# A change to a kernel

A Trainium2 kernel in raw Bass. Each change is traced through the code before it is run; then its result is given, and at the end why.

## The inputs

From the reference program:

~~~python
kernel_name = 'mk_adaln_d1_jaxref_r8_268de6'
~~~

The reference program's inputs, by name, type and shape:

~~~text
L0_attn_x: float32 [4, 512, 128]
L0_attn_norm_w: float32 [128]
L0_attn_in_w: float32 [512, 128]
L0_attn_in_b: float32 [512]
L0_attn_dwa_k: float32 [256, 1, 4]
L0_attn_dwa_b: float32 [256]
L0_attn_A: float32 [256, 16]
L0_attn_Bm: float32 [16, 256]
L0_attn_sym_k: float32 [256, 1, 9]
L0_attn_sym_b: float32 [256]
L0_attn_pw_w: float32 [256, 256]
L0_attn_pw_b: float32 [256]
L0_attn_ha_w: float32 [128, 256]
L0_attn_ha_b: float32 [128]
L0_attn_hb_w: float32 [128, 256]
L0_attn_hb_b: float32 [128]
L0_attn_fuse_w: float32 [256, 256]
L0_attn_fuse_b: float32 [256]
L0_attn_out_w: float32 [128, 256]
L0_attn_out_b: float32 [128]
L0_ffn_router_w: float32 [160, 128]
L0_ffn_expert_bias: float32 [160]
L0_ffn_w_gate: float32 [160, 64, 128]
L0_ffn_w_down: float32 [160, 128, 64]
L0_ffn_w_gate_shared: float32 [64, 128]
L0_ffn_w_down_shared: float32 [128, 64]
L0_c: float32 [4, 128]
L0_wmod: float32 [128, 768]
~~~

## The kernel

This version passes the check below. Parts that the changes do not touch are left out, as marked.

~~~python
from contextlib import ExitStack
import concourse.bass as bass
from concourse import mybir
F32 = mybir.dt.float32
F16 = mybir.dt.float16
ALU = mybir.AluOpType
ACT = mybir.ActivationFunctionType
AX = mybir.AxisListType
P = 128
B, L, D = 4, 512, 128
DI = 2 * D
ML = DI // P
DS, DC = 16, 4
KS = 9
PADL = KS // 2
NT = L // P
E, TOPK, INTER = 160, 8, 64
ROUTED_SCALE = 2.5
PAIRS = E // 2
WS = 16.0
ES = 64.0
CS = 16.0
YS = CS * ES
DUOS = PAIRS // 2
ALL = B * DUOS
HOLD = 2
LAG = 4
SRING = 4
GRING = 3
CRING = 4
AHEAD = 3
WCOLS = 1024
# ... lines 33 to 38 stand in the diff
V = {}
_at = 0
for _n, _w in (("norm_w", 1), ("in_b", 4), ("dwa_b", ML), ("sym_b", ML), ("pw_b", ML),
               ("ha_b", 1), ("hb_b", 1), ("dwa_k", ML * DC), ("sym_k", ML * KS), ("A", ML * DS), ("BmT", ML * DS),
               ("cT", B)):
    V[_n] = (_at, _w)
    _at += _w
NV = _at
M = {}
# ... lines 48 to 51 left out
    _at += _w
NM = _at
C = {}
_at = 0
for _n, _w in (("id", P), ("ones2", P), ("isym", L)):
# ... lines 57 to 82 stand in the diff
    att(0, "square")
    setup(3)
    att(0, "rms")
    setup(4)
    att(0, "hi")
    att(0, "low")
# ... lines 89 to 117 stand in the diff
    att(0, "ya1")
    setup(8)
    att(1, "square")
    att(1, "rms")
    att(0, "yb0")
    att(0, "yb1")
    att(0, "gy0")
    att(0, "gy1")
    att(1, "hi")
    att(1, "low")
    att(0, "o0")
    att(0, "o1")
    att(1, "turn")
    att(0, "x2")
# ... lines 132 to 158 stand in the diff
    att(0, "sum")
    att(1, "silu0")
    att(0, "cT")
# ... lines 162 to 181 stand in the diff
        duo(ALL + d)
    end(B - 1)
def build(nc, x, vecs, mats, wmod_d, outT_d, consts, rows, frow_d, symT, rsgT, sdT, idf_c, w_d, out):
    rowd = nc.dram_tensor("rows_mod", (1, (B - 1) * MODC), F32, kind="Internal").ap()
    cd = nc.dram_tensor("combine", (B, E, L), F32, kind="Internal").ap()
    with ExitStack() as ctx:
# ... lines 188 to 191 left out
        bank = [ctx.enter_context(nc.psum_tensor(f"bank{i}", [P, 512], F32)) for i in range(8)]
        TB, A1, A2, A3, A4, U0, U1, Y = bank
        TBh = TB[:].bitcast(F16)
        U = (U0, U1)
        w32 = sb("w32", [P, (PIECES + SHIFT) * WCOLS])
# ... lines 197 to 199 left out
        idf = sb("idf", [P, P])
# ... lines 201 to 205 left out
        wc_h, wc_l = sb("wc_h", [P, KS * DI], F16), sb("wc_l", [P, KS * DI], F16)
# ... lines 207 to 214 left out
        wo = sb("wo", [P, ML, D])
# ... lines 216 to 220 left out
        inb2, nws = sb("inb2", [P, ML]), sb("nws", [P, 1])
# ... lines 222 to 224 left out
        res = sb("res", [P, B * NT, D])
        t1, h = sb("t1", [P, NT, D]), sb("h", [P, NT, D])
        h0 = sb("h0", [P, NT, D])
        hr_h, hr_l = sb("hr_h", [P, NT, D], F16), sb("hr_l", [P, NT, D], F16)
        hnT = sb("hnT", [P, 2, L + 2 * PADL], F16)
        attw = sb("attw", [P, KS * DI])
        s32 = attw[:, 0:1024].rearrange("p (m l) -> p m l", m=ML)
        gate = attw[:, 1024:2048].rearrange("p (m l) -> p m l", m=ML)
# ... lines 233 to 236 left out
        pr, key, cw = (sb(n, [P, NT, E]) for n in ("pr", "key", "cw"))
# ... lines 238 to 242 left out
        ve, rstd, nb, mhalf, eps5 = (sb(n, [P, B * NT]) for n in ("ve", "rstd", "nb", "mhalf", "eps5"))
        ms, mse, rms, ve2, rstd2, nb2, eps6 = (sb(n, [P, NT]) for n in ("ms", "mse", "rms", "ve2", "rstd2", "nb2", "eps6"))
# ... lines 245 to 266 left out
        def v(name, i=0, n=1):
            at = V[name][0] + i
            return vec[:, at:at + n]
        def m(name, i=0, n=None):
            at, w = M[name]
            return mat[:, at + i:at + (w if n is None else i + n)]
        def k(name, rows=P):
            at, w = C[name]
# ... lines 275 to 286 left out
        ld_w = [sem(f"ld_w{i}") for i in range(PIECES)]
# ... lines 288 to 293 left out
        def modr(c, j, n=NT):
            return mod[:, c:c + 1, j * D:(j + 1) * D].broadcast_to([P, n, D])
        def staged(i):
            return w32[:, (i + SHIFT) * WCOLS:(i + SHIFT + 1) * WCOLS]
        def high(i, at=0, n=WCOLS):
            return w16[:, i * 2 * WCOLS + at:i * 2 * WCOLS + at + n]
        def low(i, at=0, n=WCOLS):
            return w16[:, (i * 2 + 1) * WCOLS + at:(i * 2 + 1) * WCOLS + at + n]
        def pair(J, q, kind):
# ... lines 303 to 310 stand in the diff
        @block.sync
        def _(sp):
            sp.dma_start(vec[:], vecs).then_inc(s["ld_vec"], 16)
            xv = x.rearrange("b (n p) d -> b p n d", p=P)
            def load_chunk(c):
                sp.dma_start(res[:, c * NT:(c + 1) * NT], xv[c]).then_inc(s[f"x_in{c}"], 16)
            load_chunk(0)
            sp.dma_start(wmod, wmod_d).then_inc(s["ld_wmod"], 16)
            sp.dma_start(mat[:, 0:NM], mats).then_inc(s["ld_mat"], 16)
            sp.dma_start(symr, symT.broadcast_to([P, KS * DI])).then_inc(s["ld_sym"], 16)
            sp.dma_start(idf[:], idf_c).then_inc(s["ld_idf"], 16)
            sp.dma_start(cst[:], consts).then_inc(s["ld_cst"], 16)
            sp.dma_start(outT[:], outT_d.rearrange("p (m d) -> p m d", m=ML)).then_inc(s["ld_outT"], 16)
            sp.dma_start(brow[:], rows.broadcast_to([P, E + D])).then_inc(s["ld_rows"], 16)
            sp.dma_start(frow, frow_d).then_inc(s["ld_frow"], 16)
            for c in range(1, B):
# ... lines 327 to 341 stand in the diff
                    sp.wait_ge(s["c_out"], 32 * (c + 1))
                if J >= CRING:
                    sp.wait_ge(s["gm"], J - CRING + 1)
                else:
                    sp.wait_ge(s["fold3"], 1)
                    sp.wait_ge(s["fold2"], 1)
                    sp.wait_ge(s["wb_ps"], 1)
                of = cd[c, 4 * d:4 * d + 4, :].rearrange("(h q) t -> h (q t)", h=2).rearrange("(o h) k -> o h k", o=1)
                sp.dma_start(cr[J % CRING], of.broadcast_to([INTER, 2, 2 * L]))\
                    .then_inc(ld_c[J % CRING], 16)
            def att(c, n):
                if n == "zmv":
                    if c:
                        sp.wait_ge(s["y_ps"], 2 * c)
                    else:
                        sp.wait_ge(s["zs_zero"], 1)
                        sp.wait_ge(s["zs_one"], 1)
                    sp.wait_ge(s["zh_set"], c + 1)
                    sp.wait_ge(s["zl_set"], c + 1)
                    for q in range(DC):
                        w = slice(32 * q, 32 * q + DS)
                        sp.dma_start(zs[w], zp[w, :, q:q + L]).then_inc(s["z_mv"], 16)
                elif n == "c_out":
                    sp.wait_ge(s["cT_set"], 2 * c + 1)
                    sp.dma_start(cd[c, 0:P, :], cT0[:]).then_inc(s["c_out"], 16)
                    sp.wait_ge(s["cT_set"], 2 * c + 2)
                    sp.dma_start(cd[c, P:E, :], cT1[:]).then_inc(s["c_out"], 16)
            def duo(J):
                if J == 0:
                    for i in range(AHEAD):
                        load(i)
                if J + AHEAD < ALL:
                    load(J + AHEAD)
# ... lines 375 to 381 stand in the diff
            g = nc.gpsimd
            g.memset(hnT[:, :, 0:PADL], 0.0).then_inc(s["pads"], 1)
            g.memset(hnT[:, :, PADL + L:], 0.0).then_inc(s["pads"], 1)
            g.memset(mhalf[:], -0.5).then_inc(s["eps_set"], 1)
            g.memset(eps5[:], 1e-5).then_inc(s["eps_set"], 1)
            g.memset(eps6[:], 1e-6).then_inc(s["eps_set"], 1)
            pool.wait_ge(s["eps_set"], 3)
            def setup(n):
                if n == 1:
                    pool.wait_ge(s["pool_zero"], 1)
                    g.memset(onec[:, DS:DS + 1], 1.0).then_inc(s["one_set"], 1)
                    pool.wait_ge(s["ld_vec"], 16)
                    for mm in range(ML):
                        for q in range(DC):
                            g.tensor_copy(bm4[:, mm, 32 * q:32 * q + DS], v("BmT", mm * DS, DS))
                        for q in (0, 32):
                            g.tensor_scalar(scol[:, mm, q:q + KS], v("sym_k", mm * KS, KS), v("in_b", ML + mm), None,
                                            ALU.mult)
                            g.tensor_copy(scol[:, mm, q + KS:q + KS + 1], v("sym_b", mm))
                        last = g.tensor_copy(a1[:, mm, 32:32 + DS], v("A", mm * DS, DS))
                    last.then_inc(s["bm_set"], 1)
                elif n == 2:
                    g.memset(zp[:, :, 0:1], 0.0).then_inc(s["pads"], 1)
                    g.memset(zp[:, :, L + 1:], 0.0).then_inc(s["pads"], 1)
                    g.memset(zs[:], 0.0).then_inc(s["zs_zero"], 1)
                    pool.wait_ge(s["zs_zero"], 1)
                    g.memset(zs[0:32, 0], WS).then_inc(s["zs_one"], 1)
            def att(c, n):
                if n == "stat":
                    w = slice(c * NT, (B if c else 1) * NT)
                    pool.wait_ge(s["aggr"], c + 1)
                    g.tensor_tensor(ve[:, w], mv[:, w, 1], eps5[:, w], ALU.add).then_inc(s["ve_set"], 1)
                    pool.wait_ge(s["ve_set"], c + 1)
                    g.tensor_tensor(rstd[:, w], ve[:, w], mhalf[:, w], ALU.pow).then_inc(s["rstd_set"], 1)
                elif n == "rms":
                    pool.wait_ge(s["sq_set"], c + 1)
                    g.tensor_tensor(mse[:], ms[:], eps6[:], ALU.add).then_inc(s["mse_set"], 1)
                    pool.wait_ge(s["mse_set"], c + 1)
                    g.tensor_tensor(rms[:], mse[:], mhalf[:, 0:NT], ALU.pow).then_inc(s["rms_set"], 1)
                elif n == "rstd2":
                    pool.wait_ge(s["aggr2"], c + 1)
                    g.tensor_tensor(ve2[:], mv2[:, :, 1], eps5[:, 0:NT], ALU.add).then_inc(s["ve2_set"], 1)
                    pool.wait_ge(s["ve2_set"], c + 1)
                    g.tensor_tensor(rstd2[:], ve2[:], mhalf[:, 0:NT], ALU.pow).then_inc(s["rstd2_set"], 1)
            walk(setup, att, nothing, nothing, nothing)
        @block.scalar
        def _(act):
# ... lines 429 to 438 left out
            def setup(n):
                if n == 0:
                    act.wait_ge(s["ld_vec"], 16)
                    a(scb, v("cT", 0, B).rearrange("p (b o) -> p b o", o=1).broadcast_to([P, B, P]), ACT.Silu)\
                        .then_inc(s["scb_set"], 1)
                    act.wait_ge(s["pool_zero"], 1)
                    for mm in range(ML):
                        for q in range(DC):
                            last = a(ak[:, mm, 32 * q:32 * q + DS], v("A", mm * DS, DS), ACT.Identity,
                                     scale=v("dwa_k", mm * DC + q))
                    last.then_inc(s["ak_set"], 1)
                    rows_of(0)
                elif n == 2:
                    act.wait_ge(s["row_ps"], 1)
                    a(row4[:, 0:512], A1[0:B], ACT.Copy)
                    a(row4[:, 512:MODC], A2[0:B, 0:MODC - 512], ACT.Copy).then_inc(s["row_half"], 1)
                elif n == 4:
                    taps_hi(0)
                    taps_hi(1)
                elif n == 5:
                    taps_hi(2)
                    act.wait_ge(s["sc_ps"], 1)
                    a(rsym[0:32], A3[0:32, 0:DI], ACT.Copy, scale=ES)
                    a(tmp_h[32:64, 0], A3[32:64, 0:DI], ACT.Copy, scale=ES).then_inc(s["sc_hi"], 1)
                    act.wait_ge(s["winf_set"], 2)
                    a(win_h[:], winf[:, 0:DI], ACT.Copy).then_inc(s["win_hi"], 1)
                    act.wait_ge(s["nws_set"], 2)
                    act.wait_ge(s["fold2"], 1)
                    a(wz_h[:], A4[:, 0:P], ACT.Identity, scale=nws[:, 0:1]).then_inc(s["wz_hi"], 1)
                elif n == 7:
                    act.wait_ge(s["fold3"], 1)
                    a(waf_h[:], Y[:, 0:DI], ACT.Copy, scale=ES / WS).then_inc(s["waf_hi"], 1)
                    act.wait_ge(s["wb_ps"], 1)
                    a(wb[:].rearrange("p m o -> p (m o)"), TB[:], ACT.Copy, scale=ES).then_inc(s["wb_set"], 1)
                elif n == 8:
                    act.wait_ge(s["ld_rows"], 16)
                    a(rrtr[0:32], ebias[0:32], ACT.Copy, scale=ES)
                    a(tmp_h[32:64, 2, 0:E], ebias[32:64], ACT.Copy, scale=ES).then_inc(s["rr_set"], 1)
                    act.wait_ge(s["ld_rsg"], 16)
                    a(rsg_h[:], rsg[:], ACT.Copy, scale=ES).then_inc(s["rsg_hi"], 1)
                    act.wait_ge(s["ld_sd"], 16)
                    a(sdw[:], sdf[:], ACT.Copy, scale=YS).then_inc(s["sdw_set"], 1)
            def piece(i0, i1):
                for i in range(i0, i1):
                    act.wait_ge(ld_w[i], 16)
                    if i >= SHIFT:
# ... lines 485 to 498 stand in the diff
                    if c:
                        act.wait_ge(s["hnT_ps"], c)
                    for t in range(NT):
                        last = a(hr_h[:, t, :], h[:, t, :], ACT.Square, scale=D ** -0.5, accum_out=ms[:, t:t + 1])
                    last.then_inc(s["sq_set"], 1)
                elif n == "hi":
                    act.wait_ge(s["rms_set"], c + 1)
                    for t in range(NT):
                        a(hr_h[:, t, :], h[:, t, :], ACT.Identity, scale=rms[:, t:t + 1]).then_inc(s["hr_hi"], 1)
                elif n == "zh":
# ... lines 509 to 514 left out
                    a(zp[:, 0, 1:L + 1], A4[:], ACT.Identity, bias=zb[:, 0:1]).then_inc(s["zh_set"], 1)
                elif n == "hnT":
# ... lines 517 to 520 left out
                    a(hnT[:, :, PADL:PADL + L], TBh.rearrange("p (a l) -> p a l", a=2), ACT.Copy)\
                        .then_inc(s["hnT_set"], 1)
                elif n in ("silu0", "silu1"):
                    q = int(n[4])
                    if c:
# ... lines 526 to 545 stand in the diff
                elif n == "xh":
                    b = c % 2
                    act.wait_ge(s["h2T_ps"], c + 1)
                    if c >= 2:
                        act.wait_ge(s["up_ps"], 2 * DUOS * (c - 1))
                    a(x_h[b][:], TB[:], ACT.Copy).then_inc(s["xh_set"], 1)
                elif n == "prob":
                    if c:
                        act.wait_ge(s["cw_set"], c)
                    for q in range(2):
                        act.wait_ge(s["lg_ps"], 2 * c + q + 1)
                        a(pr[:, 2 * q:2 * q + 2, :], (A4, A3)[q][:, 0:2 * E].rearrange("p (n e) -> p n e", n=2),
                          ACT.Sigmoid, scale=1.0 / ES).then_inc(s["pr_set"], 1)
                elif n == "ss":
# ... lines 560 to 562 left out
                    a(ss32[:], TB[0:INTER, :], ACT.Silu, scale=1.0 / ES).then_inc(s["ss_set"], 1)
                elif n == "cT_sb":
                    if c:
                        act.wait_ge(s["c_out"], 32 * c)
                    act.wait_ge(s["cT_ps"], 2 * c + 1)
                    a(cT0[:], A4[:], ACT.Copy).then_inc(s["cT_set"], 1)
                    act.wait_ge(s["cT_ps"], 2 * c + 2)
                    a(cT1[:], A3[0:E - P, :], ACT.Copy).then_inc(s["cT_set"], 1)
            def duo(J):
                def silu(q):
                    act.wait_ge(s["up_ps"], 2 * J + q + 1)
                    a(sr[J % SRING][:, q * L:(q + 1) * L], U[q][:], ACT.Silu, scale=1.0 / ES).then_inc(s["s_done"], 1)
                if J < ALL:
                    if J >= SRING:
                        act.wait_ge(s["lo_set"], J - SRING + 1)
# ... lines 578 to 586 stand in the diff
                    if n >= GRING:
                        act.wait_ge(s["dn_ps"], n - GRING + 1)
                    elif n == 0:
                        act.wait_ge(s["row_ps"], 1)
                        act.wait_ge(s["rr_set"], 2)
# ... lines 592 to 594 left out
            def evict(c):
                act.wait_ge(s["dn_ps"], (c + 1) * DUOS)
                act.wait_ge(s["gb_set"], 4)
                if c:
                    act.wait_ge(s["yT_ps"], c)
                a(yT[:], Y[:], ACT.Identity, scale=gbc[:, c:c + 1]).then_inc(s["y_set"], 1)
            def end(c):
# ... lines 602 to 605 left out
        def _(dve):
            e = nc.vector
            def gains(rw, mag, sgn, done):
                e.tensor_scalar(rw[:, 1, :], rw[:, 1, :], 1.0, None, ALU.add).then_inc(done, 1)
                e.tensor_scalar(rw[:, 4, :], rw[:, 4, :], 1.0, None, ALU.add).then_inc(done, 1)
                e.tensor_scalar(sgn, rw[:, 2, :], 0.0, 2.0, ALU.is_ge, ALU.mult).then_inc(done, 1)
                dve.wait_ge(done, 3)
                e.scalar_tensor_tensor(out=mag, in0=sgn, scalar=-1.0, in1=rw[:, 2, :], op0=ALU.add, op1=ALU.mult)\
                    .then_inc(done, 1)
                dve.wait_ge(done, 4)
                e.tensor_scalar(mag, mag, 0.25, None, ALU.max).then_inc(done, 1)
                dve.wait_ge(done, 5)
                e.scalar_tensor_tensor(out=rw[:, 2, :], in0=sgn, scalar=-1.0, in1=mag, op0=ALU.add, op1=ALU.mult)\
                    .then_inc(done, 1)
            def taps(q):
                return slice(q * KS * DI // SYMQ, (q + 1) * KS * DI // SYMQ)
            def sym(q):
                w = symr[:, taps(q)].rearrange("p (t o) -> p t o", o=DI)
                e.tensor_tensor(w, w, over(winf[:, DI:], KS // SYMQ), ALU.mult).then_inc(s["sym_set"], 1)
# ... lines 625 to 628 left out
            def setup(n):
# ... lines 630 to 685 left out
            def gates():
                dve.wait_ge(s["gb_ps"], 1)
                e.tensor_scalar(gbs[:], TB[:, 0:B], 0.0, 2.0, ALU.is_ge, ALU.mult).then_inc(s["gb_set"], 1)
# ... lines 689 to 692 left out
                e.tensor_scalar(gbm[:], gbm[:], 0.25, 1.0 / YS, ALU.max, ALU.mult).then_inc(s["gb_set"], 1)
# ... lines 694 to 701 left out
            def att(c, n):
                tiles = slice(c * NT, c * NT + NT)
                xc = res[:, tiles, :]
                if n == "stat":
                    all_ = range(c, B if c else 1)
                    w = slice(c * NT, (all_[-1] + 1) * NT)
                    for i in all_:
                        dve.wait_ge(s[f"x_in{i}"], 16)
                        for t in range(i * NT, i * NT + NT):
                            last = e.bn_stats(st[:, t, :], res[:, t, :])
# ... lines 712 to 715 left out
                    last.then_inc(s["aggr"], 1)
                elif n == "nb":
                    w = slice(c * NT, (B if c else 1) * NT)
                    dve.wait_ge(s["rstd_set"], c + 1)
                    e.scalar_tensor_tensor(out=nb[:, w], in0=mv[:, w, 0], scalar=-1.0, in1=rstd[:, w], op0=ALU.mult,
# ... lines 721 to 741 stand in the diff
                    e.tensor_tensor(xc, t1[:], xc, ALU.add).then_inc(s["gx_set"], 1)
                    dve.wait_ge(s["gx_set"], c + 1)
                    dve.wait_ge(s["gob_set"], c + 1)
                    e.tensor_tensor(xc, over(gob[:], NT), xc, ALU.add).then_inc(s["base_set"], 1)
                elif n == "low":
                    if c:
                        dve.wait_ge(s["hnT_ps"], c)
                    for t in range(NT):
                        dve.wait_ge(s["hr_hi"], c * NT + t + 1)
                        last = e.scalar_tensor_tensor(out=hr_l[:, t, :], in0=h[:, t, :], scalar=rms[:, t:t + 1],
                                                      in1=hr_h[:, t, :], op0=ALU.mult, op1=ALU.subtract)
                    last.then_inc(s["hr_lo"], 1)
                elif n == "wo":
# ... lines 755 to 758 left out
                    e.scalar_tensor_tensor(out=wo[:], in0=outT[:], scalar=0.5 / ES, in1=modr(c, 2, ML),
                                           op0=ALU.mult, op1=ALU.mult).then_inc(s["wo_set"], 1)
                    dve.wait_ge(s["ld_rows"], 16)
                    if c:
                        dve.wait_ge(s["base_set"], c)
                    e.tensor_tensor(gob[:], outb, mod[:, c, 2 * D:3 * D], ALU.mult).then_inc(s["gob_set"], 1)
                elif n == "zl":
# ... lines 766 to 768 left out
                    e.scalar_tensor_tensor(out=zp[:, 1, 1:L + 1], in0=A4[:], scalar=zb[:, 0:1], in1=zp[:, 0, 1:L + 1],
                                           op0=ALU.add, op1=ALU.subtract).then_inc(s["zl_set"], 1)
                elif n in ("gy0", "gy1"):
                    q = int(n[2])
                    dve.wait_ge(s["gate_set"], c * ML + q + 1)
                    dve.wait_ge(s["y_ps"], c * ML + q + 1)
                    e.scalar_tensor_tensor(out=gate[:, q, :], in0=gate[:, q, :], scalar=1.0, in1=(A1, A2)[q][:],
                                           op0=ALU.add, op1=ALU.mult).then_inc(s["gy_set"], 1)
                elif n == "x2":
                    dve.wait_ge(s["o_ps"], 2 * c + 2)
                    dve.wait_ge(s["base_set"], c + 1)
                    e.tensor_tensor(xc, A3[:].rearrange("p (n d) -> p n d", d=D), xc, ALU.add).then_inc(s["x2_set"], 1)
                elif n == "bn":
                    dve.wait_ge(s["x2_set"], c + 1)
                    for t in range(NT):
                        last = e.bn_stats(st2[:, t, :], res[:, c * NT + t, :])
                    last.then_inc(s["stats2"], 1)
                    dve.wait_ge(s["stats2"], c + 1)
# ... lines 787 to 809 stand in the diff
                    if c >= 2:
                        dve.wait_ge(s["up_ps"], 2 * DUOS * (c - 1))
                    e.tensor_tensor(x_l[b][:], TB[:], x_h[b][:], ALU.subtract).then_inc(s["xl_set"], 1)
                elif n == "max":
                    if c == 0:
# ... lines 815 to 819 left out
                elif n == "swap":
# ... lines 821 to 824 left out
                elif n == "cw":
# ... lines 826 to 830 left out
                    e.tensor_reduce(sm[:], mx[:], AX.X, ALU.add).then_inc(s["sm_set"], 1)
                elif n == "sum":
                    dve.wait_ge(s["sm_set"], c + 1)
                    e.tensor_scalar(sme[:], sm[:], 1e-9, 1.0 / (ROUTED_SCALE * CS), ALU.add, ALU.mult).then_inc(s["sme_set"], 1)
# ... lines 835 to 838 left out
                    e.tensor_tensor(cw[:], cw[:], bc(rs[:], E), ALU.mult).then_inc(s["cn_set"], 1)
            def duo(J):
# ... lines 841 to 848 left out
            def end(c):
# ... lines 850 to 859 left out
        def _(pe):
            mm = nc.tensor.matmul
            turn = nc.tensor.transpose
            def split(dst, lhs, rhs, start=True, stop=True):
                (lh, ll), (rh, rl) = lhs, rhs
                mm(dst, lh, rh, start=start, stop=False)
                mm(dst, ll, rh, start=False, stop=False)
                return mm(dst, lh, rl, start=False, stop=stop)
# ... lines 868 to 870 left out
            def setup(n):
                if n == 0:
                    pe.wait_ge(s["ld_wmod"], 16)
                    pe.wait_ge(s["scb_set"], 1)
                    rows_of(0)
                    mm(TB[:, 0:B], wmod[:, MODC:], scb[:, :, 0]).then_inc(s["gb_ps"], 1)
                    mm(A1[0:B, :], scb[:, :, 0], wmod[:, 0:512])
                    mm(A2[0:B, 0:MODC - 512], scb[:, :, 0], wmod[:, 512:MODC]).then_inc(s["row_ps"], 1)
                elif n == 2:
                    pe.wait_ge(s["ld_mat"], 16)
                    pe.wait_ge(s["bm_set"], 1)
                    for q in range(ML):
                        mm(Y[:, 0:P], m("haT", q * P, P), bm4[:, q, :], start=(q == 0), stop=(q == ML - 1))
                    for q in range(ML):
                        mm(Y[:, P:P + DI], m("hbT", q * P, P), m("pw", q * DI, DI), start=(q == 0), stop=(q == ML - 1))
                    for q in range(ML):
                        last = mm(Y[:, 384:385], m("hbT", q * P, P), v("pw_b", q), start=(q == 0), stop=(q == ML - 1))
                    last.then_inc(s["fold1"], 1)
                    pe.wait_ge(s["ak_set"], 1)
                    for q in range(ML):
                        mm(A4[:, 0:P], m("inv", q * D, D), ak[:, q, :], start=(q == 0), stop=(q == ML - 1))
                    for q in range(ML):
                        mm(A4[:, P:P + 1], ak[:, q, :], v("in_b", ML + q), start=(q == 0), stop=False)
                    for q in range(ML):
                        last = mm(A4[:, P:P + 1], a1[:, q, :], v("dwa_b", q), start=False, stop=(q == ML - 1))
                    last.then_inc(s["fold2"], 1)
                    pe.wait_ge(s["ld_idf"], 16)
                    for q in range(ML):
                        last = turn(A3[0:64, q * P:(q + 1) * P], scol[:, q, :], idf[:])
                    last.then_inc(s["sc_ps"], 1)
                elif n == 6:
                    pe.wait_ge(s["fold1_sb"], 1)
                    pe.wait_ge(s["one_set"], 1)
                    pe.wait_ge(s["ld_frow"], 16)
                    mm(Y[:, 0:DI], gmat, m("fuseT", 0, DI), start=True, stop=False)
                    mm(Y[:, 0:DI], byc, m("fuseT", 0, DI), start=False, stop=False)
                    mm(Y[:, 0:DI], jbc, m("fuseT", DI, DI), start=False, stop=False)
                    mm(Y[:, 0:DI], onec, frow, start=False, stop=True).then_inc(s["fold3"], 1)
                    pe.wait_ge(s["hnT_set"], 1)
                    for q in range(ML):
                        last = mm(TB[:, q * DI:(q + 1) * DI], qmat[:, q * P:(q + 1) * P], m("fuseT", DI, DI))
                    last.then_inc(s["wb_ps"], 1)
            def taps(q, k0, i0, i1, w_h, w_l, bk, start, ready):
                for i in range(i0, i1):
                    if ready and i % (KS // SYMQ) == 0:
                        pe.wait_ge(s["wc_lo"], i // (KS // SYMQ) + 1)
                    w = slice(i * DI + q * P, i * DI + (q + 1) * P)
                    split(bk[:], (w_h[:, w], w_l[:, w]),
                          (hnT[:, 0, i + k0:i + k0 + L], hnT[:, 1, i + k0:i + k0 + L]),
                          start=start and i == i0, stop=False)
            def att(c, n):
                if n == "turn":
                    pe.wait_ge(s["ld_cst"], 16)
                    pe.wait_ge(s["hr_lo"], c + 1)
                    if c == 0:
# ... lines 926 to 953 stand in the diff
                    split(A4[:], (wz_h[:], wz_l[:]), (hnT[:, 0, PADL:PADL + L], hnT[:, 1, PADL:PADL + L])).then_inc(s["z_ps"], 1)
                elif n == "gate":
                    if c:
                        pe.wait_ge(s["cT_set"], 2 * c)
                    else:
                        pe.wait_ge(s["win_lo"], 1)
                    pe.wait_ge(s["zl_set"], c + 1)
                    for q in range(ML):
                        w = slice(q * P, (q + 1) * P)
                        split((A3, A4)[q][:], (win_h[:, w], win_l[:, w]),
                              (hnT[:, 0, PADL:PADL + L], hnT[:, 1, PADL:PADL + L])).then_inc(s["gate_ps"], 1)
                elif n in ("ya0", "ya1"):
# ... lines 966 to 981 left out
                elif n in ("o0", "o1"):
                    if n == "o0":
                        pe.wait_ge(s["gy_set"], c * ML + ML)
                        pe.wait_ge(s["wo_set"], c + 1)
                    for t in (0, 1) if n == "o0" else (2, 3):
                        w = slice(t * P, (t + 1) * P)
                        for i in range(ML):
# ... lines 989 to 1004 stand in the diff
                        pe.wait_ge(s["rr_set"], 2)
                        pe.wait_ge(s["rsg_lo"], 1)
                    pe.wait_ge(s["xl_set"], c + 1)
                    pe.wait_ge(s["gate_set"], c * ML + ML)
                    pe.wait_ge(s["zl_set"], 2 if c == 0 else c + 1)
                    for t in range(NT):
# ... lines 1011 to 1013 left out
                        dst = (A4, A3)[t // 2][:, t % 2 * E:(t % 2 + 1) * E]
                        mm(dst, k("ones2", 64), rrtr[:], start=True, stop=False)
                        b = c % 2
                        last = split(dst, (x_h[b][:, w], x_l[b][:, w]), (rsg_h[:, 0:E], rsg_l[:, 0:E]), start=False)
                        if t % 2:
                            last.then_inc(s["lg_ps"], 1)
                elif n == "shup":
                    pe.wait_ge(s["xl_set"], c + 1)
                    b = c % 2
                    split(TB[0:INTER, :], (rsg_h[:, E:], rsg_l[:, E:]), (x_h[b][:], x_l[b][:])).then_inc(s["sh_ps"], 1)
# ... lines 1024 to 1032 left out
            def duo(J):
# ... lines 1034 to 1037 left out
                if J < ALL and J % DUOS == 0:
                    pe.wait_ge(s["xl_set"], J // DUOS + 1)
                for q in range(2):
                    if J < ALL:
# ... lines 1042 to 1046 left out
                        split(U[q][:], pair(J, q, 0), (x_h[b][:], x_l[b][:])).then_inc(s["up_ps"], 1)
                    if n >= 0 and d == 0 and q == 0:
# ... lines 1049 to 1053 left out
                        pe.wait_ge(s["ss_set"], c + 1)
                        mm(Y[:], sdw[:], ss32[:], start=True, stop=False).then_inc(s["sd_ps"], 1)
                    if n >= 0:
                        if q == 0:
                            pe.wait_ge(s["lo_set"], n + 1)
                            if c == 0 and d % (PER // 2) == 0:
                                pe.wait_ge(s["w_lo"], 2 * (d // (PER // 2)) + 2)
                        w_ = slice(q * L, (q + 1) * L)
                        last = split(Y[:], pair(n, q, 1), (gh[n % GRING][:, w_], gl[n % GRING][:, w_]), start=False,
                                     stop=(d == DUOS - 1 and q == 1))
                        if q:
# ... lines 1065 to 1074 stand in the diff
                    last = turn(TB[:, t * P:(t + 1) * P], yT[:, t * P:(t + 1) * P], idf[:])
                last.then_inc(s["yT_ps"], 1)
            walk(setup, att, nothing, duo, end)
_W = "L0_attn_"
_F = "L0_ffn_"
def kernel(**inputs):
# ... lines 1081 to 1083 left out
    a = {n: np.asarray(t) for n, t in inputs.items()}
    def blocks(t):
        return np.concatenate(np.split(t.reshape(t.shape[0], -1), t.shape[0] // P), 1)
    w = {n[len(_W):]: t for n, t in a.items() if n.startswith(_W)}
    f = {n[len(_F):]: t for n, t in a.items() if n.startswith(_F)}
# ... lines 1089 to 1122 left out
~~~

## The check

Each version is built for the chip and then run in the instruction-level simulator with its race detector on. The run must end, and the outputs must be finite and agree with the reference within bounds. A version can fail by a data race, a semaphore race, a deadlock, NaN or inf, wrong values, a read of memory that it has not written, or a refusal by the build. The simulator fills memory that was never written with NaN and refuses most reads of bytes that still belong to an earlier tile. The race detector takes semaphore waits and drains, with what follows from them, as order. Queue order serves between TensorE's matmuls and transposes, except in the row-tile case below; on another engine it does not order a compute instruction's write after an earlier compute instruction's read, whatever the distance. It also counts as data races, when nothing orders them, two engines on one PSUM bank and 32-partition quadrant, reads included; two matmuls from different row tiles of one tiling mode into one bank and quadrant; and two Pool instructions in which different Q7 cores both read or both write the same 16 partitions, the cores being counted from each operand's start partition. A wait on an engine's compute instruction covers its earlier compute instructions. Most reads of SBUF or PSUM bytes last written under another tensor's name are refused, padding included.

## Change 1, to the kernel above

~~~diff
--- before.py
+++ after.py
@@ -33,6 +33,7 @@
 PIECES = 2 * PAIRS * P // WCOLS
 PER = WCOLS // P
 SHIFT = 2
+EARLY = 8
 SYMQ = 3
 SPLIT = 6
 MODC = 5 * D
@@ -57,26 +58,28 @@
     C[_n] = (_at, _w)
     _at += _w
 NCST = _at
-FIRST = {
-    0: ("ya0", "silu1"), 1: ("ya1",), 2: ("gate",), 3: ("tanh", "yb0"), 4: ("yb1", "gy0"), 5: ("gy1", "wo"),
-    6: ("base0",), 7: ("o0", "base1"), 8: ("o1",), 9: ("x2",), 10: ("bn",),
-    11: ("rstd2",), 12: ("t2",), 13: ("h2m",), 14: ("h2a",), 16: ("turn2",), 17: ("table", "xh"), 18: ("xl",),
-    20: ("logit", "shup"), 21: ("prob", "ss"), 22: ("max",), 23: ("swap", "cw"), 24: ("sum",), 26: ("cT",), 27: ("cT_sb",), 28: ("c_out",),
+REST = {
+    0: ("z",), 1: ("zh",), 2: ("zl",), 3: ("zmv", "base0"), 4: ("gate", "base1"), 5: ("ya0", "tanh0", "wo"), 6: ("ya1", "tanh1"),
+    7: ("yb0",), 8: ("yb1", "gy0"), 9: ("gy1",), 11: ("o0",), 12: ("o1",), 13: ("x2",), 14: ("bn",), 15: ("rstd2",), 16: ("nb2",),
+    17: ("t2a",), 18: ("t2b",), 19: ("h2m",), 20: ("h2a",), 22: ("turn2",), 23: ("xh",), 24: ("xl",), 26: ("logit", "shup"),
+    27: ("prob",), 28: ("ss",), 29: ("max",), 30: ("swap",), 31: ("cw",), 32: ("sum",), 34: ("cT",), 35: ("cT_sb", "c_out"),
 }
-LATER = {
-    0: ("turn",), 1: ("hnT",), 2: ("z", "conv0a"), 3: ("zh", "conv0b"), 4: ("zl", "conv0c"), 5: ("zmv", "conv1a", "silu0"),
-    6: ("conv1b",), 7: ("conv1c",), 8: ("gate", "silu1"), 9: ("ya0", "tanh"), 10: ("ya1", "wo"), 11: ("yb0",),
-    12: ("yb1", "gy0"), 13: ("gy1", "base0"), 14: ("base1",), 15: ("o0",), 16: ("o1",), 17: ("x2",), 18: ("bn",),
-    19: ("rstd2",), 20: ("t2",), 21: ("h2m",), 22: ("h2a",), 24: ("turn2",), 25: ("table", "xh"), 26: ("xl",), 28: ("logit", "shup"),
-    29: ("prob", "ss"), 30: ("max",), 31: ("swap", "cw"), 32: ("sum",), 34: ("cT",), 35: ("cT_sb", "c_out"),
+FRONT = {
+    7: ("t1a",), 8: ("t1b",), 10: ("hm",), 11: ("ha",), 12: ("square",), 13: ("rms",), 15: ("hi",), 16: ("low",), 18: ("turn",),
+    19: ("hnT",), 30: ("silu0",), 37: ("silu1",),
 }
-NORM = {31: ("t1",), 32: ("hm",), 33: ("ha",), 34: ("square",), 35: ("rms",), 36: ("hi",), 37: ("low",)}
+TAPS = {20: 1, 21: 1, 22: 1, 23: 1, 24: 1, 25: 1, 27: 2, 28: 2, 29: 1, 30: 1, 31: 1, 32: 1, 33: 1, 35: 1, 36: 1}
+PIECE_AT = [round(1 + 2.6 * i) for i in range(PIECES - 6)]
+def front(d):
+    done = sum(n for at, n in TAPS.items() if at < d)
+    return FRONT.get(d, ()) + tuple(f"conv{i // KS}:{i % KS}:{i % KS + 1}" for i in range(done, done + TAPS.get(d, 0)))
 def walk(setup, att, piece, duo, end):
     setup(0)
     att(0, "stat")
     att(0, "nb")
     setup(1)
-    att(0, "t1")
+    att(0, "t1a")
+    att(0, "t1b")
     att(0, "hm")
     att(0, "ha")
     setup(2)
@@ -89,29 +92,32 @@
     att(0, "turn")
     att(0, "hnT")
     setup(5)
-    att(0, "conv0a")
+    att(0, "conv0:0:3")
     setup(6)
     att(0, "z")
     att(0, "zh")
     att(0, "zl")
     att(0, "zmv")
-    att(0, "conv0b")
+    setup(20)
+    att(0, "conv0:3:6")
     setup(7)
-    att(0, "conv0c")
+    att(0, "conv0:6:9")
     att(0, "silu0")
     att(0, "wo")
     att(0, "base0")
     att(0, "base1")
     att(1, "stat")
-    att(0, "conv1a")
-    att(0, "conv1b")
-    att(0, "conv1c")
+    att(0, "conv1:0:3")
+    att(0, "conv1:3:6")
+    att(0, "conv1:6:9")
     att(1, "nb")
     piece(0, 3)
     att(0, "silu1")
     att(0, "gate")
-    att(0, "tanh")
-    att(1, "t1")
+    att(0, "tanh0")
+    att(0, "tanh1")
+    att(1, "t1a")
+    att(1, "t1b")
     att(1, "hm")
     att(1, "ha")
     att(0, "ya0")
@@ -132,27 +138,29 @@
     att(1, "hnT")
     att(0, "bn")
     att(0, "rstd2")
+    att(0, "nb2")
     att(1, "z")
-    att(1, "conv0a")
-    att(1, "conv0b")
-    att(0, "t2")
+    att(1, "conv0:0:3")
+    att(1, "conv0:3:6")
+    att(0, "t2a")
+    att(0, "t2b")
     att(0, "h2m")
     att(0, "h2a")
     att(1, "zh")
     att(1, "zl")
     att(1, "zmv")
     piece(3, 4)
-    att(1, "conv0c")
+    att(1, "conv0:6:9")
     att(0, "turn2")
     att(0, "table")
     att(0, "xh")
     att(0, "xl")
-    att(1, "conv1a")
+    att(1, "conv1:0:3")
     att(0, "logit")
     att(0, "shup")
     att(0, "prob")
     att(0, "ss")
-    att(1, "conv1b")
+    att(1, "conv1:3:6")
     att(0, "max")
     att(0, "swap")
     att(0, "cw")
@@ -162,20 +170,22 @@
     att(0, "cT_sb")
     att(0, "c_out")
     piece(4, 6)
-    att(1, "conv1c")
+    att(1, "conv1:6:9")
+    att(1, "silu1")
     ready = 6
     for c in range(B):
-        plan = {0: FIRST, B - 1: {}}.get(c, LATER)
         for d in range(DUOS):
             duo(c * DUOS + d)
             if d == LAG and c:
                 end(c - 1)
-            for n in plan.get(d, ()):
-                att(c + 1, n)
+            if c + 1 < B and not (c == 0 and d < 4 and d != 3):
+                for n in REST.get(d, ()):
+                    if c or n != "zmv":
+                        att(c + 1, n)
             if c + 2 < B:
-                for n in NORM.get(d, ()):
+                for n in front(d):
                     att(c + 2, n)
-            if c == 0 and d % 2 == 1 and ready < PIECES:
+            if c == 0 and d in PIECE_AT:
                 piece(ready, ready + 1)
                 ready += 1
     for d in range(LAG):
@@ -303,8 +313,6 @@
             u = (J % DUOS) * 2 + q
             i, at = 2 * (u // PER) + kind, u % PER * P
             return high(i, at, P), low(i, at, P)
-        def HB(c):
-            return h if c else h0
         def nothing(*_):
             return None
         block = ctx.enter_context(nc.Block())
@@ -327,15 +335,19 @@
                 load_chunk(c)
             sp.dma_start(rsg[:], rsgT).then_inc(s["ld_rsg"], 16)
             sp.dma_start(sdf[:], sdT).then_inc(s["ld_sd"], 16)
-            for i in range(PIECES):
-                if i == 12:
+            def weights(i0, i1):
+                for i in range(i0, i1):
+                    sp.dma_start(staged(i), w_d[:, i * WCOLS:(i + 1) * WCOLS]).then_inc(ld_w[i], 16)
+            weights(0, EARLY)
+            def setup(n):
+                if n == 20:
                     sp.wait_ge(s["row_set"], 6)
                     sp.dma_start(rowd.rearrange("o (b j) -> (o b) j", b=B - 1), row4[1:B]).then_inc(s["row_out"], 16)
-                elif i == PIECES - 3:
+                    weights(EARLY, EARLY + 2)
                     sp.wait_ge(s["row_out"], 16)
                     sp.dma_start(mod[:, 1:B].rearrange("p b j -> p (b j)"), rowd.broadcast_to([P, (B - 1) * MODC]))\
                         .then_inc(s["ld_mod"], 16)
-                sp.dma_start(staged(i), w_d[:, i * WCOLS:(i + 1) * WCOLS]).then_inc(ld_w[i], 16)
+                    weights(EARLY + 2, PIECES)
             def load(J):
                 c, d = divmod(J, DUOS)
                 if d == 0:
@@ -375,7 +387,7 @@
             def end(c):
                 sp.wait_ge(s["fin"], c + 1)
                 sp.dma_start(ov[c], res[:, c * NT:(c + 1) * NT]).then_inc(s["out_st"], 16)
-            walk(nothing, att, nothing, duo, end)
+            walk(setup, att, nothing, duo, end)
             sp.wait_ge(s["out_st"], 16 * B)
         @block.gpsimd
         def _(pool):
@@ -485,14 +497,14 @@
                         act.wait_ge(s["w_lo"], i - SHIFT + 1)
                     a(high(i), staged(i), ACT.Copy, scale=ES).then_inc(s["w_hi"], 1)
             def att(c, n):
-                if n == "t1":
+                if n in ("t1a", "t1b"):
                     act.wait_ge(s["nb_set"], 1 + (c > 0))
-                    act.wait_ge(s["base_set"], 1 if c == 1 else c)
-                    if c >= 2:
-                        act.wait_ge(s["hm_set"], 2 * c)
-                    for t in range(NT):
+                    if c:
+                        act.wait_ge(s["u_set"], c)
+                        act.wait_ge(s["hr_lo"], c)
+                    for t in (0, 1) if n == "t1a" else (2, 3):
                         w = slice(c * NT + t, c * NT + t + 1)
-                        last = a(t1[:, t, :], res[:, c * NT + t, :], ACT.Identity, bias=nb[:, w], scale=rstd[:, w])
+                        last = a(h[:, t, :], res[:, c * NT + t, :], ACT.Identity, bias=nb[:, w], scale=rstd[:, w])
                     last.then_inc(s["t1_set"], 1)
                 elif n == "square":
                     act.wait_ge(s["hn_set"], c + 1)
@@ -526,20 +538,20 @@
                         act.wait_ge(s["y_ps"], 2 * c)
                     act.wait_ge(s["conv_ps"], c * ML + q + 1)
                     a(s32[:, q, :], (A1, A2)[q][:], ACT.Silu, scale=1.0 / ES).then_inc(s["s_set"], 1)
-                elif n == "tanh":
+                elif n in ("tanh0", "tanh1"):
+                    q = int(n[4])
                     if c:
                         act.wait_ge(s["o_ps"], 2 * c)
-                    for q in range(ML):
-                        act.wait_ge(s["gate_ps"], c * ML + q + 1)
-                        a(gate[:, q, :], (A3, A4)[q][:], ACT.Tanh, bias=inb2[:, q:q + 1], scale=0.5 / ES)\
-                            .then_inc(s["gate_set"], 1)
-                elif n == "t2":
+                    act.wait_ge(s["gate_ps"], c * ML + q + 1)
+                    a(gate[:, q, :], (A3, A4)[q][:], ACT.Tanh, bias=inb2[:, q:q + 1], scale=0.5 / ES)\
+                        .then_inc(s["gate_set"], 1)
+                elif n in ("t2a", "t2b"):
                     act.wait_ge(s["nb2_set"], c + 1)
                     act.wait_ge(s["base_set"], c + 1)
-                    if c == 0:
-                        act.wait_ge(s["h_set"], 2)
-                    for t in range(NT):
-                        a(t1[:, t, :], res[:, c * NT + t, :], ACT.Identity, bias=nb2[:, t:t + 1],
+                    if c:
+                        act.wait_ge(s["h2T_ps"], c)
+                    for t in (0, 1) if n == "t2a" else (2, 3):
+                        a(h0[:, t, :], res[:, c * NT + t, :], ACT.Identity, bias=nb2[:, t:t + 1],
                           scale=rstd2[:, t:t + 1]).then_inc(s["t2_set"], 1)
                 elif n == "table":
                     a(dum[:], v("cT"), ACT.Sigmoid).then_inc(s["table_set"], 1)
@@ -578,9 +590,9 @@
                     elif J == 0:
                         act.wait_ge(s["wb_ps"], 1)
                         act.wait_ge(s["win_lo"], 1)
+                    if J >= DUOS and J % DUOS == LAG:
+                        evict(J // DUOS - 1)
                     silu(0)
-                if J >= DUOS and J % DUOS == LAG:
-                    evict(J // DUOS - 1)
                 n = J - HOLD
                 if 0 <= n < ALL:
                     act.wait_ge(s["gm"], n + 1)
@@ -721,21 +733,14 @@
                                            op1=ALU.mult).then_inc(s["nb_set"], 1)
                 elif n == "hm":
                     mod_ready(c)
-                    dve.wait_ge(s["t1_set"], c + 1)
-                    if c == 1:
-                        dve.wait_ge(s["hr_lo"], 1)
-                        dve.wait_ge(s["hr_hi"], NT)
-                        dve.wait_ge(s["u_set"], 1)
-                    elif c:
-                        dve.wait_ge(s["h2T_ps"], c)
-                    e.tensor_tensor(h[:], t1[:], modr(c, 1), ALU.mult).then_inc(s["h_set"], 1)
+                    dve.wait_ge(s["t1_set"], 2 * c + 2)
+                    e.tensor_tensor(h[:], h[:], modr(c, 1), ALU.mult).then_inc(s["h_set"], 1)
                 elif n == "ha":
                     dve.wait_ge(s["h_set"], c + 1)
                     e.tensor_tensor(h[:], h[:], modr(c, 0), ALU.add).then_inc(s["hn_set"], 1)
                 elif n == "base0":
                     dve.wait_ge(s["hn_set"], c + 1)
-                    if c == 1:
-                        dve.wait_ge(s["hm_set"], 2)
+                    dve.wait_ge(s["gx_set"], c)
                     e.tensor_tensor(t1[:], h[:], modr(c, 2), ALU.mult).then_inc(s["u_set"], 1)
                 elif n == "base1":
                     dve.wait_ge(s["u_set"], c + 1)
@@ -787,23 +792,20 @@
                     for t in range(NT):
                         last = e.bn_aggr(mv2[:, t, :], st2[:, t, :])
                     last.then_inc(s["aggr2"], 1)
-                elif n == "rstd2":
+                elif n == "nb2":
                     dve.wait_ge(s["rstd2_set"], c + 1)
                     e.scalar_tensor_tensor(out=nb2[:], in0=mv2[:, :, 0], scalar=-1.0, in1=rstd2[:], op0=ALU.mult,
                                            op1=ALU.mult).then_inc(s["nb2_set"], 1)
                 elif n == "h2m":
-                    if c == 0:
-                        dve.wait_ge(s["hr_lo"], 2)
-                        dve.wait_ge(s["hr_hi"], 2 * NT)
                     for i in range(2):
                         w = slice(2 * i, 2 * i + 2)
                         dve.wait_ge(s["t2_set"], c * NT + 2 * i + 2)
-                        e.tensor_tensor(HB(c)[:, w], t1[:, w], modr(c, 4, 2), ALU.mult).then_inc(s["hm_set"], 1)
+                        e.tensor_tensor(h0[:, w], h0[:, w], modr(c, 4, 2), ALU.mult).then_inc(s["hm_set"], 1)
                 elif n == "h2a":
                     for i in range(2):
                         w = slice(2 * i, 2 * i + 2)
                         dve.wait_ge(s["hm_set"], 2 * c + i + 1)
-                        e.tensor_tensor(HB(c)[:, w], HB(c)[:, w], modr(c, 3, 2), ALU.add).then_inc(s["h2_set"], 1)
+                        e.tensor_tensor(h0[:, w], h0[:, w], modr(c, 3, 2), ALU.add).then_inc(s["h2_set"], 1)
                 elif n == "xl":
                     b = c % 2
                     dve.wait_ge(s["xh_set"], c + 1)
@@ -926,28 +928,30 @@
                         pe.wait_ge(s["gb_set"], 2)
                     elif c == 1:
                         pe.wait_ge(s["wb_set"], 1)
+                    elif c == 2:
+                        pe.wait_ge(s["ss_set"], 1)
                     else:
-                        pe.wait_ge(s["ss_set"], c)
+                        pe.wait_ge(s["fin"], c - 2)
                     for a, t_ in enumerate((hr_h, hr_l)):
                         for t in range(NT):
                             last = turn(TBh[:, a * L + t * P:a * L + (t + 1) * P], t_[:, t, :], k("id"))
                     last.then_inc(s["hnT_ps"], 1)
                 elif n[0:4] == "conv":
-                    q, i = int(n[4]), "abc".index(n[5])
+                    q, i0, i1 = (int(i) for i in n[4:].split(":"))
                     bk = (A1, A2)[q]
-                    if i == 0:
+                    if i0 == 0:
                         pe.wait_ge(s["hnT_set"], c + 1)
                         if c:
                             pe.wait_ge(s["gy_set"], 2 * (c - 1) + q + 1)
-                    taps(q, 0, 3 * i, 3 * i + 3, wc_h, wc_l, bk, i == 0, c + q == 0)
-                    if i == 2:
+                    taps(q, 0, i0, i1, wc_h, wc_l, bk, i0 == 0, c + q == 0)
+                    if i1 == KS:
                         if c + q == 0:
                             pe.wait_ge(s["sc_lo"], 1)
                         mm(bk[:], rsym[:, q * P:(q + 1) * P], k("isym", 64), start=False, stop=True).then_inc(s["conv_ps"], 1)
                 elif n == "z":
                     pe.wait_ge(s["hnT_set"], c + 1)
                     if c:
-                        pe.wait_ge(s["cT_set" if c > 1 else "gate_set"], 2 * (c - 1) if c > 1 else 2)
+                        pe.wait_ge(s["cT_set" if c > 1 else "gate_set"], 2 * c)
                     else:
                         pe.wait_ge(s["wz_lo"], 1)
                         pe.wait_ge(s["zb_set"], 1)
@@ -989,16 +993,14 @@
                             last = mm(A3[:, w], gate[:, i, w], wo[:, i, :], start=(i == 0), stop=(i == ML - 1))
                     last.then_inc(s["o_ps"], 1)
                 elif n == "turn2":
-                    if c == 0:
-                        pe.wait_ge(s["hnT_set"], 2)
-                    elif c == 1:
-                        pe.wait_ge(s["ss_set"], 1)
+                    if c + 1 < B:
+                        pe.wait_ge(s["hnT_set"], c + 2)
                     else:
                         pe.wait_ge(s["fin"], c - 1)
                     for t in range(NT):
                         if t % 2 == 0:
                             pe.wait_ge(s["h2_set"], 2 * c + t // 2 + 1)
-                        last = turn(TB[:, t * P:(t + 1) * P], HB(c)[:, t, :], idf[:])
+                        last = turn(TB[:, t * P:(t + 1) * P], h0[:, t, :], idf[:])
                     last.then_inc(s["h2T_ps"], 1)
                 elif n == "logit":
                     if c == 0:
@@ -1065,10 +1067,8 @@
                             last.then_inc(s["dn_ps"], 1)
             def end(c):
                 pe.wait_ge(s["y_set"], c + 1)
-                if c + 2 < B:
-                    pe.wait_ge(s["hnT_set"], c + 3)
-                elif c + 2 == B:
-                    pe.wait_ge(s["ss_set"], B)
+                if c + 1 < B:
+                    pe.wait_ge(s["ss_set"], c + 2)
                 else:
                     pe.wait_ge(s["fin"], c)
                 for t in range(NT):
~~~

### Trace

1. Hunks in order.
- Constants: `EARLY = 8`; PIECES is 2*80*128/1024 = 20.
- Plans: FIRST, LATER and NORM become REST, FRONT, TAPS, PIECE_AT and `front(d)`; this moves the place of many att calls.
- Setup walk: t1, tanh and t2 split in two, conv given as tap ranges, `setup(20)`, `nb2`, and `silu1` of chunk 1 added.
- Loop: REST calls chunk c+1, front calls chunk c+2, and the pieces follow PIECE_AT.
- HB removed, so h0 serves every chunk's second norm.
- SP: weight loads split around `setup(20)`; its walk now takes setup.
- ACT: t1 writes h; tanh0/tanh1; t2 writes h0; evict moves before silu(0) and under `J < ALL`.
- DVE: hm in place, base0 waits gx_set, nb2 renamed, h2m/h2a on h0.
- PE: new waits for turn (TB), conv ranges (A1, A2), z (A4), turn2 (TB) and end (TB).

2. SP order. Formerly pieces 0 to 11 loaded before the row_set wait; now 0 to 7 do. Formerly pieces 17 to 19 followed the row_out wait; now 10 to 19 do. Every load comes no earlier against those waits than before. PIECE_AT has 14 entries, 1, 4, 6, 9, 11 and so on up to round(34.8) = 35, which carry pieces 6 to 19. Piece 18 is called at d = 32 and first used at d = 36; piece 19 is called at d = 35 and used at n = 36, thus J = 40. No shortage of pieces arises.

3. h under the new t1. Does ACT overwrite h while chunk c-1 is still read? The readers are square, hi, low and base0. ACT waits `u_set >= c` (base0) and `hr_lo >= c` (low, which waited on every hr_hi, which came after rms_set and hence after square). For c = 2, t1a is at d = 7 of loop 0, while base0 of chunk 1 is at d = 3. The two waits cover the readers, provided DVE reaches them. t1_set rises by two per chunk, and hm waits for `2 * c + 2`.

4. h0 under the new t2. For c >= 1, ACT waits `h2T_ps >= c`, so turn2 of the previous chunk has finished reading. h2m waits t2_set at c*4+2 and c*4+4 and then works in place. h2a follows on hm_set. TB takes h2 only after h2_set. Nothing is open here.

5. TB by hand. Loop 0: turn(2) at d = 18 waits `ss_set >= 1`, which setup supplies; hnT(2) is at 19; turn2(1) at 22 waits hnT_set 3; shup(1) waits xl_set 2; ss(1) makes ss_set 2. Loop 1: end(0) at d = 4 waits ss_set 2; turn(3) waits fin 1; turn2(2) waits hnT_set 4. Loop 2: end(1) waits ss_set 3; turn2(3) waits fin 2. Loop 3: end(2) waits ss_set 4; end(3) waits fin 3. In the written order each wait has its increment before it.

6. Now REST for chunk 1 in loop 0. The filter skips d = 0, 1 and 2, whose z, zh and zl setup already did. At d = 3 zmv is dropped and `att(1, "base0")` runs: DVE waits hn_set 2 and gx_set 1, writes t1, and u_set becomes 2.
At d = 4 come `gate` and `base1`. Does base1 find its gob? On DVE, base1 waits u_set 2, adds t1 into res, waits `gx_set` 2, then executes `dve.wait_ge(s["gob_set"], c + 1)` with c = 1, so 2.
The printed increment is in wo: `e.tensor_tensor(gob[:], outb, mod[:, c, 2 * D:3 * D], ALU.mult).then_inc(s["gob_set"], 1)`. It is also on DVE, once per chunk. wo(0) ran in setup, giving 1. wo(1) stands at `5: ("ya0", "tanh0", "wo")`, after base1 in DVE's own stream. The removed plans had wo at 5 with base1 at 7, and wo at 10 with base1 at 14.
DVE therefore waits on an increment that only a later instruction of its own queue makes. wo itself waits `base_set >= 1`, already met, so a swapped order would have run; the written order cannot.

7. Could another engine raise gob_set? gob has its one printed writer in that DVE branch. Lines 755 to 758 are left out, but they precede the wo instructions within the same branch, so they cannot run earlier than d = 5. Under the printed lines the count at base1(1) stays 1.

8. Consequence. With DVE stopped in loop 0 at d = 4, its later duo work never issues; lo_set, gm and the rest cease, ACT stops at `lo_set` or `gm`, PE at `lo_set`, and SP at gm or fin. The kernel cannot end.

9. TAPS. Two convolutions of nine taps need 18. The entries are d = 20 to 25, one each, 6; d = 27 and 28, two each, 10; d = 29 to 33, one each, 15; d = 35 and 36, 17. The last index is thus 16, which is `conv1:7:8`; index 17, `conv1:8:9`, is never issued.
In conv only `if i1 == KS` issues the closing matmul with `conv_ps`. After setup conv_ps is 4, and conv0(2) makes it 5 at d = 28. At d = 37 ACT's silu1(2) waits `conv_ps >= 2 * 2 + 1 + 1`, that is 6. The next increment would be conv0(3) in loop 1, which waits `hnT_set >= 4`, an ACT instruction behind the blocked silu1(2). This is a second cycle, met later than the one in step 6, and independent of it.

10. Remaining places. z(2) in loop 1 waits cT_set 4, which cT_sb(1) at d = 35 of loop 0 supplies. z(1) waits gate_set 2, which tanh1(0) supplies before it. tanh0 and tanh1 each wait their own gate_ps and o_ps 2c, so gate is free. base0's t1 write waits gx_set c, so base1's read of the previous chunk is done. nb2 is written on DVE after h2m of the previous chunk, which had waited on all of its t2_set. The evict move keeps its J values, all below ALL except J = 160, whose call is dropped under `J < ALL`; lines 602 to 605 for end on ACT are left out, so whether the last chunk is evicted there is not shown.

11. Weighing. The accesses of h, h0 and t1 are ordered by printed waits. Two waits are not met on any schedule: gob_set at base1(1), first, in loop 0 at d = 4, and conv_ps at silu1(2), at d = 37. Both are independent of timing and stop the run before the outputs are written. The forecast is a hang, with DVE stopped at its gob_set wait.

Verdict before the run: it deadlocks (chance of passing: 3 in 100).

### Result

The version deadlocked.

~~~text
DeadlockException: Deadlock detected!
simulate(): machine quiescent with 44 timeline(s) still parked — deadlock:
  core 0 I-138: parked on SemWait { wait: SyncWait { sync_type: semaphore, id: 222, ant_name: Some("gm"), wait_mode: sem_ge_imm, wait_value: Some(6), wait_reg: None }, receive_overhead_ns: 0 }
  core 0 I-2449: parked on SemWait { wait: SyncWait { sync_type: semaphore, id: 189, ant_name: Some("gob_set"), wait_mode: sem_ge_imm, wait_value: Some(2), wait_reg: None }, receive_overhead_ns: 7 }
  core 0 I-3890: parked on SemWait { wait: SyncWait { sync_type: semaphore, id: 224, ant_name: Some("lo_set"), wait_mode: sem_ge_imm, wait_value: Some(4), wait_reg: None }, receive_overhead_ns: 29 }
[cut]
~~~

## Trying a fix

Step 6 found this fault: I-2449, gob_set at 2, is base1(1) waiting for wo(1), queued behind it on DVE. The gm and lo_set waits follow, as step 8 says; the message is cut. wo must precede base1. Step 9's seventeen taps need their eighteenth, added at 34 before silu1.

~~~diff
--- before.py
+++ after.py
@@ -60,5 +60,5 @@
 NCST = _at
 REST = {
-    0: ("z",), 1: ("zh",), 2: ("zl",), 3: ("zmv", "base0"), 4: ("gate", "base1"), 5: ("ya0", "tanh0", "wo"), 6: ("ya1", "tanh1"),
+    0: ("z",), 1: ("zh",), 2: ("zl",), 3: ("zmv", "base0"), 4: ("gate", "wo", "base1"), 5: ("ya0", "tanh0"), 6: ("ya1", "tanh1"),
     7: ("yb0",), 8: ("yb1", "gy0"), 9: ("gy1",), 11: ("o0",), 12: ("o1",), 13: ("x2",), 14: ("bn",), 15: ("rstd2",), 16: ("nb2",),
     17: ("t2a",), 18: ("t2b",), 19: ("h2m",), 20: ("h2a",), 22: ("turn2",), 23: ("xh",), 24: ("xl",), 26: ("logit", "shup"),
@@ -69,5 +69,5 @@
     19: ("hnT",), 30: ("silu0",), 37: ("silu1",),
 }
-TAPS = {20: 1, 21: 1, 22: 1, 23: 1, 24: 1, 25: 1, 27: 2, 28: 2, 29: 1, 30: 1, 31: 1, 32: 1, 33: 1, 35: 1, 36: 1}
+TAPS = {20: 1, 21: 1, 22: 1, 23: 1, 24: 1, 25: 1, 27: 2, 28: 2, 29: 1, 30: 1, 31: 1, 32: 1, 33: 1, 34: 1, 35: 1, 36: 1}
 PIECE_AT = [round(1 + 2.6 * i) for i in range(PIECES - 6)]
 def front(d):
~~~

wo(c) now raises gob_set to c + 1 before base1(c) asks for it, and its own printed wait, base_set at c, belongs to the previous chunk. The taps now total 18, so conv1:8:9 at d = 36 issues the closing matmul and conv_ps reaches 6 before silu1(2) at 37. The remaining risk is in left-out waits of wo, ya and hnT, or a race that the hang hid. Chance of passing: 82 in 100.

The patched version passed the check.

The run confirms that the version with both lines patched ends with correct outputs; it was not run on a chip. The REST hunk cures the wait for `gob_set`, and neither hunk was tested alone. `wo` moves up one step of the plan and a single tap is added at d = 34. No wait is added, and nothing that the change set out to do is given up.

## Why change 1 failed

The rule comes from the code: a `wait_ge` holds its engine's queue, so an increment issued later by that same queue cannot satisfy it. The removed plans had protected this order by calling `wo` before `base1` for chunks 1 to 3; the setup walk does so for chunk 0. A chip would hang too, because the code itself makes the wait unsatisfiable, and the Trainium skill's page "Debugging Trainium Hangs" gives unsatisfiable waits as a usual cause.

The trace in hindsight. Step 6 decided it. Step 10 is false in one clause: "all below ALL except J = 160, whose call is dropped". `J % DUOS == LAG` with DUOS = 40 and LAG = 4 gives 44, 84 and 124; 160 leaves remainder 0, and `duo` ends at 163, so no `evict` call is dropped.

Step 9's count holds. The second hang that it predicts was never reached in a run, since the first stopped the kernel earlier. The patched version lacks it, because the entry at 34 makes 18 taps.

To carry over. When a schedule table reorders stages that share one engine's queue, check, for each wait whose increment is made on that same queue, that the stage making it is called earlier there. Check also that split loop counts add up to the total which triggers the closing increment.
